# A change to a kernel

A Trainium2 kernel in raw Bass. Each change is traced through the code before it is run; then its result is given, and at the end why.

## The inputs

From the reference program:

~~~python
kernel_name = 'mk_gps_d1_gnn_r8_0c7856'
~~~

The reference program's inputs, by name, type and shape:

~~~text
x: float32 [1250, 1024]
src: int32 [40000]
dst: int32 [40000]
L0_gnn_W: float32 [1024, 1024]
L0_gnn_b: float32 [1024]
L0_mix_w_qkv: float32 [1024, 3072]
L0_mix_b_qkv: float32 [3072]
L0_mix_w_proj: float32 [1024, 1024]
L0_mix_b_proj: float32 [1024]
L0_ffn_w_gate: float32 [384, 1024]
L0_ffn_w_up: float32 [384, 1024]
L0_ffn_w_down: float32 [1024, 384]
~~~

## The kernel

This version passes the check below. Parts that the changes do not touch are left out, as marked.

~~~python
from contextlib import ExitStack
import concourse.bass as bass
from concourse import mybir
F32 = mybir.dt.float32
F32R = mybir.dt.float32r
F16 = mybir.dt.float16
BF16 = mybir.dt.bfloat16
I32 = mybir.dt.int32
ALU = mybir.AluOpType
ACT = mybir.ActivationFunctionType
AX = mybir.AxisListType
ds = bass.ds
# ... lines 13 to 16 left out
def gps_layer(nc, x, src, dst, w_gnn, b_gnn, w_qkv, b_qkv, w_proj, b_proj, w_gate, w_up, w_down, out):
    N, D = x.shape
    P = 125
    T = N // P
    KD = D // 128
    E = src.shape[0]
    Q = 4
    G = E // (P * Q)
    HC = 512
    NH, HD = 16, 64
    HK = HC // 2
    NPAIR = NH // 2
    I = w_up.shape[0]
    KI = I // 128
    CW = 418
    CS = (N - CW) // 2
    NC = 3
# ... lines 34 to 48 left out
    def pack(at, end, *tensors):
        made = []
        for name, shape, dt in tensors:
            made.append(place(name, shape, dt, at))
            at += size(shape, dt)
        assert at <= end, (tensors[0][0], at - end)
        return made
    RX = region(T * D * 4)
    R1 = region(T * D * 4)
    R2 = region(T * D * 4)
    RA = region(size([P, T, N], F32))
    RW = region(2 * KD * HC * 4)
    end = top[0]
# ... lines 62 to 73 stand in the diff
    (xTh, xTl, RK, L) = pack(R2, RW,
        ("xTh", [128, KD, N], F32R), ("xTl", [128, KD, N], F32R),
        ("RK", [128, 2, 2, HC], F32),
        ("L", [128, NPAIR // 2, 128], F32))
    (WAh, WAl) = pack(RW, end, ("WAh", [128, KD, HC], F32R), ("WAl", [128, KD, HC], F32R))
# ... lines 79 to 89 stand in the diff
        ("tmp", [P, 4, HK], F32))
    (Q0h, Q0l) = pack(RX, R1, ("Q0h", [128, NPAIR // 2, N], F32R), ("Q0l", [128, NPAIR // 2, N], F32R))
    (Q1h, Q1l) = pack(R1, R2, ("Q1h", [128, NPAIR // 2, N], F32R), ("Q1l", [128, NPAIR // 2, N], F32R))
    QS = [(Q0h, Q0l), (Q1h, Q1l)]
    (Q0u, Q0v) = pack(RX, R1, ("Q0u", [128, NPAIR // 2, N], F32), ("Q0v", [128, NPAIR // 2, N], F32))
    (Q1u, Q1v) = pack(R1, R2, ("Q1u", [128, NPAIR // 2, N], F32), ("Q1v", [128, NPAIR // 2, N], F32))
    QF = [(Q0u, Q0v), (Q1u, Q1v)]
    (MBh, MBl, xs, bp) = pack(R2, RA, ("MBh", [128, NPAIR, HC], F32R), ("MBl", [128, NPAIR, HC], F32R),
        ("xs", [P, 3, HC], F32), ("bp", [P, HC], F32))
    MS = [(place("MAh", [128, NPAIR, HC], F32R, RW), place("MAl", [128, NPAIR, HC], F32R, RW + KD * HC * 4)), (MBh, MBl)]
    Ar = place("Ar", [P, T, N], F32R, RA)
    X1 = place("X1", [P, T, D], F32, R2)
    HS = [pack(r, r + T * D * 4, (f"hs{n}h", [P, T, HC], F32R), (f"hs{n}l", [P, T, HC], F32R)) for n, r in enumerate((RX, R1))]
    hr = place("hr", [P, 8, HC], F32, RW)
    x2 = place("x2", [P, T, D], F32, RX)
# ... lines 105 to 111 left out
    ident = place("ident", [128, 128], F32)
    KVB = place("KVB", [128, NPAIR, 128], F32)
    mask = place("mask", [128, 128], F32)
    ones = place("ones", [128, 2], F32)
    b8 = place("b8", [KD, 128], F32, R2 + 16384)
    bq = place("bq", [128, KD], F32)
# ... lines 118 to 122 left out
    bnd = place("bnd", [1, 3 * T + 2], I32)
# ... lines 124 to 128 left out
    A_d = nc.dram_tensor("A_d", [N, N], F32, kind="Internal").ap()
    h_d = nc.dram_tensor("h_d", [N, D], F32, kind="Internal").ap()
    y_d = nc.dram_tensor("y_d", [N, D], F32, kind="Internal").ap()
    W_d = nc.dram_tensor("W_d", [3, 2, 128, 3 * D], F32, kind="Internal").ap()
    s1 = small[0:P, 0:T]; negm = small[0:P, T:2 * T]; s2 = small[0:P, 2 * T:3 * T]
    rstd = small[0:P, 3 * T:4 * T]; nmr = small[0:P, 4 * T:5 * T]
    deg = small[0:P, 5 * T:6 * T]; dis = small[0:P, 6 * T:7 * T]
    mhalf = small[0:P, 7 * T:8 * T]
    var2 = small[0:P, 8 * T:9 * T]; rstd2 = small[0:P, 9 * T:10 * T]
    nmr2 = small[0:P, 10 * T:11 * T]; m2 = small[0:P, 11 * T:12 * T]
    amax = small[:, 120:140]
    gmax = small[:, 140:150]
    sc = small[:, 150:170]
# ... lines 142 to 149 stand in the diff
        bank = [ctx.enter_context(nc.psum_tensor(f"bank{i}", [128, 512], F32)) for i in range(8)]
        def sem(name):
            return ctx.enter_context(nc.semaphore(name))
        s_consts = sem("consts")
        s_ld_e = sem("ld_e")
        s_ld_x = sem("ld_x")
        s_ld_bq = sem("ld_bq")
        s_ef = sem("ef")
        s_cmm_ready = sem("cmm_ready")
        s_e_tr = sem("e_tr")
        s_eT_ready = sem("eT_ready")
        s_rng_mm = sem("rng_mm")
# ... lines 162 to 168 stand in the diff
        s_self_loops = sem("self_loops")
        s_d_acc = sem("d_acc")
        s_a_st = sem("a_st")
        s_deg_mm = sem("deg_mm")
        s_deg_cp = sem("deg_cp")
        s_dmax = sem("dmax")
        s_dmax_all = sem("dmax_all")
        s_flag = sem("flag")
# ... lines 177 to 181 left out
        s_xn_ready = sem("xn_ready")
        s_tr_mm = sem("tr_mm")
        s_tr_hi = sem("tr_hi")
        s_tr_lo = sem("tr_lo")
# ... lines 186 to 191 left out
        s_f_st = sem("f_st")
# ... lines 193 to 202 left out
        s_sp_lo = sem("sp_lo")
        s_ld_bk = sem("ld_bk")
        s_kv_free = sem("kv_free")
        s_kv_mm = sem("kv_mm")
        s_kv_raw = sem("kv_raw")
        s_kv_er = sem("kv_er")
        s_kv_ready = sem("kv_ready")
        s_kvt_mm = sem("kvt_mm")
        s_kvt_a = sem("kvt_a")
        s_kvt_d = sem("kvt_d")
        s_q_mm = sem("q_mm")
        s_q_e = sem("q_e")
        s_q_r = sem("q_r")
# ... lines 216 to 223 left out
        s_m_mm = sem("m_mm")
# ... lines 225 to 237 left out
        s_ld_x1 = sem("ld_x1")
# ... lines 239 to 280 left out
        s_ld_k = [s_ld_k0, s_ld_k1]
# ... lines 282 to 285 left out
        def cols(h):
            return slice(HC * h, HC * (h + 1))
        def f32(t):
            return t.bitcast(F32)
        @block.sync
        def _(sp):
            wk = w_qkv.rearrange("(k p) n -> p k n", p=128)
            wp = w_proj.rearrange("(k p) n -> p k n", p=128)
            for i, e in enumerate((dst, src)):
                sp.dma_start(Ei[:, i, :], e.rearrange("(g p) -> g p", p=Q * P)).then_inc(s_ld_e, 16)
            sp.dma_start(b8[:], b_qkv[0:D].rearrange("(k p) -> k p", p=128)).then_inc(s_ld_bq, 16)
            sp.dma_start(X[:], x.rearrange("(t p) d -> p t d", p=P)).then_inc(s_ld_x, 16)
            sp.wait_ge(s_xn_ready, T)
            sp.dma_start(bg[:], b_gnn.partition_broadcast(P)).then_inc(s_ld_bg, 16)
            down = w_down.rearrange("(p a) i -> p (a i)", p=128)
            for n in range(GJ + FJ):
                f = n - GJ
                if f < 0:
                    to, rows = wr[:, n % 2, :], w_gnn[128 * n:128 * (n + 1), :]
                elif f < 3:
                    to, rows = fr[:, f % 2, :], down[:, D * f:D * (f + 1)]
# ... lines 307 to 312 stand in the diff
            sp.wait_ge(s_a_st, 16 * T)
            for n in range(32):
                c, kp = divmod(n, 4)
                if n >= 2 and n - 2 < 24:
                    sp.wait_ge(s_sp_lo, n - 1)
                elif n >= 2:
                    sp.wait_ge(s_m_mm, 2 * (n - 2 - 24 + 1))
                for half in range(2):
                    if c < 4:
                        w = wk[:, 2 * kp:2 * kp + 2, D * (1 + half) + HK * c:D * (1 + half) + HK * (c + 1)]
                    else:
                        c0 = HC * (c % 2) + HK * half
                        w = (wk if c < 6 else wp)[:, 2 * kp:2 * kp + 2, c0:c0 + HK]
                    sp.dma_start(RK[:, n % 2, :, HK * half:HK * (half + 1)], w).then_inc(s_ld_k[n % 2], 16)
                if n == 3:
                    sp.wait_ge(s_f_st, 32 * FJ)
                    sp.dma_start(bkv[:], b_qkv[D:3 * D].partition_broadcast(P)).then_inc(s_ld_bk, 16)
            xt = x.rearrange("(t p) d -> t p d", p=P)
            yt = y_d.rearrange("(t p) d -> t p d", p=P)
            ht = h_d.rearrange("(t p) d -> t p d", p=P)
            sp.wait_ge(s_q_mm, NQ)
            sp.dma_start(bp[:], b_proj[cols(0)].partition_broadcast(P)).then_inc(s_ld_bp, 16)
            for i in range(3):
                sp.dma_start(xs[:, i, :], xt[i][:, cols(0)]).then_inc(s_xs[i], 16)
            sp.wait_ge(s_m_mm, 2 * NPAIR)
            sp.dma_start(Ar[:].bitcast(F32), A_d.rearrange("(t p) n -> p t n", p=P)).then_inc(s_ld_a, 16)
            def gnn_features(n):
                if n >= 8:
                    sp.wait_ge(s_hs_lo, n - 7)
                sp.dma_start(hr[:, n % 8, :], ht[n % T][:, cols(n // T)]).then_inc(s_hr[n % 8], 16)
            for i in range(3, 2 * T):
                if i == T:
                    sp.wait_ge(s_p_ev, T)
                    sp.dma_start(bp[:], b_proj[cols(1)].partition_broadcast(P)).then_inc(s_ld_bp, 16)
                if i == T + 4:
                    sp.wait_ge(s_p_mm, T)
                    for n in range(4):
                        sp.wait_ge(s_hst[n], 16 * 5)
                    for n in range(8):
                        gnn_features(n)
                sp.wait_ge(s_ys[i % 3], 16 * (i // 3))
                sp.dma_start(xs[:, i % 3, :], xt[i % T][:, cols(i // T)]).then_inc(s_xs[i % 3], 16)
# ... lines 355 to 363 stand in the diff
            sp.wait_ge(s_xq_mm, 3 * KD)
            for part, t in enumerate((Wgh, Wgl)):
                sp.dma_start(f32(t[:].rearrange("p k n -> p (k n)")), W_d[1, part]).then_inc(s_ld_wg, 16)
            sp.wait_ge(s_u_mm, 2 * KI * NC)
            for part, t in enumerate((Wdh, Wdl)):
                sp.dma_start(f32(t[:].rearrange("p k n -> p (k n)")), W_d[0, part]).then_inc(s_ld_wd, 16)
            ot = out.rearrange("(t p) d -> t p d", p=P)
            for t in range(T):
                sp.wait_ge(s_dn_ev, 2 * (t + 1))
                sp.dma_start(ot[t], X1[:, t, :]).then_inc(s_stored, 16)
            sp.wait_ge(s_stored, 16 * T)
        @block.gpsimd
        def _(pool):
# ... lines 377 to 393 left out
            const(pool.affine_select(out=ident[:], in_=ident[:], compare_op=ALU.not_equal, fill=1.0, base=0, pattern=[[-1, 128]], channel_multiplier=1))
# ... lines 395 to 400 left out
            pool.wait_ge(s_consts, CONSTS)
            pool.wait_ge(s_sum2, T)
            pool.tensor_scalar(s2, s2, 1.0 / D, 1e-5, ALU.mult, ALU.add).then_inc(s_pchain, 1)
            pool.wait_ge(s_pchain, 1)
            pool.tensor_tensor(rstd, s2, mhalf, ALU.pow).then_inc(s_pchain, 1)
# ... lines 406 to 422 stand in the diff
            pool.partition_all_reduce(gmax[:, 8:9], gmax[:, 9:10], 128, bass.bass_isa.ReduceOp.max).then_inc(s_dmax_all, 1)
            ht = h_d.rearrange("(t p) d -> t p d", p=P)
            for i in range(2 * T):
                pool.wait_ge(s_h_b, i + 1)
                pool.dma_start(ht[i % T][:, cols(i // T)], hst[:, i % 4, :]).then_inc(s_hst[i % 4], 16)
                n = AFTER.get(i, 0)
                if n >= GJ:
                    f = n - GJ
                    pool.wait_ge(s_wt_hi, 2 * (n + 1))
                    pool.wait_ge(s_wt_lo, 2 * (n + 1))
                    for part, t in enumerate((FSh, FSl)):
                        if f < 3:
                            to = W_d[0, part][:, D * f:D * (f + 1)].rearrange("p (k n) -> p k n", n=128)
                        else:
                            w, a = divmod(f - 3, KI)
                            to = W_d[1 + w, part].rearrange("p (k n) -> p k n", n=I)[:, :, 128 * a:128 * (a + 1)]
                        pool.dma_start(to, f32(t[:])).then_inc(s_f_st, 16)
            def lows(i):
                half, c, m = i // (4 * NC), i // 4 % NC, i % 4
# ... lines 442 to 445 left out
            for i in range(NQ):
                half, c, m = i // (4 * NC), i // 4 % NC, i % 4
# ... lines 448 to 467 left out
        def _(act):
            act.wait_ge(s_ld_x, 16)
            act.wait_ge(s_consts, CONSTS)
            for t in range(T):
                act.activation(xn[:, t, :], X[:, t, :], ACT.Copy, accum_out=s1[:, t:t + 1]).then_inc(s_sum1, 1)
            act.wait_ge(s_sum1, T)
            act.activation(negm, s1, ACT.Copy, scale=-1.0 / D).then_inc(s_mean1, 1)
            act.wait_ge(s_mean1, 1)
            for t in range(T):
                act.activation(xn[:, t, :], X[:, t, :], ACT.Square, bias=negm[:, t:t + 1], accum_out=s2[:, t:t + 1]).then_inc(s_sum2, 1)
            act.wait_ge(s_rstd_ready, 1)
            for t in range(T):
                act.activation(xn[:, t, :], X[:, t, :], ACT.Identity, scale=rstd[:, t:t + 1], bias=nmr[:, t:t + 1]).then_inc(s_xn_ready, 1)
            for t in range(T):
                act.wait_ge(s_a_mm, t + 1)
# ... lines 483 to 495 stand in the diff
                    b = 4 * (u % 2)
                    ps = bank[4 + u % 4][:, :].rearrange("p (k n) -> p k n", n=128)
                    act.wait_ge(s_wt_mm, u + 1)
                    if n < GJ:
                        h, a = divmod(n, 4)
                        act.activation(WS[1 - h][0][:, b:b + 4, 128 * a:128 * (a + 1)], ps, ACT.Copy).then_inc(s_wt_hi, 1)
                    else:
                        if u % 2 == 0 and n > GJ:
                            act.wait_ge(s_f_st, 32 * (n - GJ))
                        act.activation(FSh[:, b:b + 4, :], ps, ACT.Copy).then_inc(s_wt_hi, 1)
            def split_high(n, to, waits):
                act.wait_ge(s_ld_k[n % 2], waits)
                act.activation(WS[to][0][:, 2 * (n % 4):2 * (n % 4) + 2, :], RK[:, n % 2, :, :], ACT.Copy).then_inc(s_sp_hi, 1)
# ... lines 509 to 517 left out
            with act.Fori(0, 2) as jj:
                for par in range(2):
                    j = jj * 2 + par
                    for t in range(T):
# ... lines 522 to 525 left out
                        if t % 2 == 1 and t < 8:
                            kp = t // 2
# ... lines 528 to 538 left out
            def finish_query(i):
                half, c, m = i // (4 * NC), i // 4 % NC, i % 4
# ... lines 541 to 544 left out
            def query_high(i):
                half, c, m = i // (4 * NC), i // 4 % NC, i % 4
# ... lines 547 to 550 left out
            for i in range(NQ):
                half, c, m = i // (4 * NC), i // 4 % NC, i % 4
# ... lines 553 to 590 left out
            for g in range(2):
                for i in range(KI):
                    for c in range(NC):
                        o = (CW - CS) * (c > 0)
                        act.wait_ge(s_u_mm, n + 1)
                        act.activation((up, gate)[g][:, i, CS * c + o:CS * c + CW], bank[n % 4][:, o:CW], ACT.Copy, scale=sc[:, 0:1]).then_inc(s_u_ev, 1)
# ... lines 597 to 600 left out
            for k in range(KI):
                act.activation(oh[:, k, :], gate[:, k, :], ACT.Copy, bias=-MAGIC).then_inc(s_o_hi, 1)
        @block.vector
        def _(dve):
            dve.wait_ge(s_ld_e, 16 * 2)
            dve.wait_ge(s_consts, CONSTS)
            for i in range(2):
                dve.tensor_copy(Ef[:, i, :], Ei[:, i, :]).then_inc(s_ef, 1)
            dve.wait_ge(s_ef, 2)
            dve.tensor_reduce(cmm[:, 0:1], Ef[:, 0, :], AX.X, ALU.min).then_inc(s_cmm_ready, 1)
            dve.tensor_reduce(cmm[:, 1:2], Ef[:, 0, :], AX.X, ALU.max).then_inc(s_cmm_ready, 1)
# ... lines 612 to 617 stand in the diff
            dve.scalar_tensor_tensor(out=ov[:], in0=bank[1][0:T, 0:G], scalar=tb[:, 0:1], in1=ovt[:], op0=ALU.is_ge, op1=ALU.mult).then_inc(s_rng_ready, 1)
            dve.wait_ge(s_rng_ready, 2)
            dve.tensor_tensor(rev[:], ov[:], rev[:], ALU.mult).then_inc(s_rng_ready, 1)
            dve.tensor_tensor(gp1[:], ov[:], gp1[:], ALU.mult).then_inc(s_rng_ready, 1)
            dve.wait_ge(s_rng_ready, 4)
            dve.tensor_reduce(tl[:, 0:1], rev[:], AX.X, ALU.max).then_inc(s_rng_ready, 1)
            dve.tensor_reduce(tl[:, 1:2], gp1[:], AX.X, ALU.max).then_inc(s_rng_ready, 1)
            dve.wait_ge(s_rng_ready, 6)
            dve.tensor_scalar(tl[:, 2:3], tl[:, 0:1], -1.0, float(G), ALU.mult, ALU.add).then_inc(s_rng_ready, 1)
            dve.wait_ge(s_rng_ready, 7)
            dve.tensor_scalar(tl[:, 3:4], tl[:, 2:3], float(G - 2), None, ALU.min).then_inc(s_rng_ready, 1)
            dve.wait_ge(s_rng_ready, 8)
            dve.tensor_scalar(tl[:, 4:5], tl[:, 3:4], 2.0, None, ALU.add).then_inc(s_rng_ready, 1)
# ... lines 631 to 637 left out
            dve.tensor_tensor(ov[0:1, 0:T], ovt[0:1, 0:T], ovt[0:1, T:2 * T], ALU.subtract).then_inc(s_rng_ready, 1)
            dve.tensor_copy(bnd[0:1, T:3 * T], ovt[0:1, T:3 * T]).then_inc(s_bnd_ready, 1)
            dve.wait_ge(s_rng_ready, 13)
            dve.tensor_scalar(bnd[0:1, 0:T], ov[0:1, 0:T], float(G), None, ALU.add).then_inc(s_bnd_ready, 1)
            dve.wait_ge(s_bnd_ready, 2)
            dve.sem_inc(s_oh_free, Q)
            dve.sem_inc(s_a_ev, 2)
            dve.sem_inc(s_kvt_a, 4)
            dve.sem_inc(s_kvt_d, 2)
            dve.wait_ge(s_eT_ready, 2)
            with dve.Fori(0, T) as t:
                first = dve.value_load(bnd[0:1, ds(t, 1)], min_val=0, max_val=2 * G)
                begin = dve.value_load(bnd[0:1, ds(t + T, 1)], min_val=0, max_val=G * T)
                last = dve.value_load(bnd[0:1, ds(t + 2 * T, 1)], min_val=2, max_val=G * T)
                with dve.Fori(begin, last) as step:
# ... lines 653 to 675 stand in the diff
                i.then_inc(s_fq, 1)
                dve.wait_ge(s_fq, cq[0])
            def quantise_weight(n):
                w = fr[:, n % 2, :]
                w3 = w.rearrange("p (b e) -> p b e", e=BLK)
                dve.wait_ge(s_ld_j[n % 2], 16 * (n // 2 + 1))
                link(dve.tensor_reduce(wmx[:, 0, :], w3, AX.X, ALU.max, apply_absolute_value=True))
                link(dve.tensor_scalar(wmx[:, 0, :], wmx[:, 0, :], 1.0 / WMAX, FLOOR, ALU.mult, ALU.max))
                link(dve.reciprocal(wmx[:, 1, :], wmx[:, 0, :]))
                link(dve.tensor_tensor(w3, w3, wmx[:, 1, :].unsqueeze(2).to_broadcast([128, NB, BLK]), ALU.mult))
                link(dve.tensor_scalar(w, w, MAGIC, MAGIC, ALU.add, ALU.subtract))
                link(dve.tensor_scalar(w, w, WMAX, -WMAX - 1.0, ALU.min, ALU.max))
                link(dve.tensor_tensor(w3, w3, wmx[:, 0, :].unsqueeze(2).to_broadcast([128, NB, BLK]), ALU.mult))
            def low(n):
                for u in (2 * n, 2 * n + 1):
# ... lines 691 to 693 left out
                    if n < GJ:
                        h, a = divmod(n, 4)
                        at = (slice(0, 128), slice(b, b + 4), slice(128 * a, 128 * (a + 1)))
                        dve.tensor_tensor(WS[1 - h][1][at], ps, f32(WS[1 - h][0][at]), ALU.subtract).then_inc(s_wt_lo, 1)
                    else:
                        if u % 2 == 0 and n > GJ:
                            dve.wait_ge(s_f_st, 32 * (n - GJ))
                        dve.tensor_tensor(FSl[:, b:b + 4, :], ps, f32(FSh[:, b:b + 4, :]), ALU.subtract).then_inc(s_wt_lo, 1)
            def split_low(n, to):
                at = (slice(0, 128), slice(2 * (n % 4), 2 * (n % 4) + 2), slice(0, HC))
                dve.wait_ge(s_sp_hi, n + 1)
                dve.tensor_tensor(WS[to][1][at], RK[:, n % 2, :, :], f32(WS[to][0][at]), ALU.subtract).then_inc(s_sp_lo, 1)
            dve.wait_ge(s_ld_bg, 16)
            for n in range(4):
                low(n)
            for i in range(2 * T):
                h = i // T
                dve.wait_ge(s_h_mm, i + 1)
# ... lines 712 to 717 stand in the diff
                    if GJ <= n + 1 < GJ + FJ:
                        quantise_weight(n + 1)
                if i in SPLIT0:
                    split_low(SPLIT0[i], 1)
            dve.wait_ge(s_ld_bk, 16)
            dve.wait_ge(s_h_b, 2 * T)
            dve.sem_inc(s_kv_free, 5)
            dve.sem_inc(s_kv_ready, 2)
            with dve.Fori(0, 2) as jj:
                for par in range(2):
                    j = jj * 2 + par
                    for t in range(T + 1):
                        if t < T:
                            dve.wait_ge(s_kv_mm, j * T + t + 1)
                            dve.tensor_tensor(KV[:, t, 0:HK], bank[t % 5][0:P, 0:HK], bkv[:, ds(j * HK, HK)], ALU.add)
                            dve.tensor_tensor(KV[:, t, HK:HC], bank[t % 5][0:P, HK:HC], bkv[:, ds(j * HK + D, HK)], ALU.add).then_inc(s_kv_raw, 1)
# ... lines 734 to 738 left out
                        if t % 2 == 1 and t < 8:
                            kp = t // 2
# ... lines 741 to 748 left out
            def invert(i):
                half, c, m = i // (4 * NC), i // 4 % NC, i % 4
# ... lines 751 to 756 left out
            for i in range(NQ):
                half, c, m = i // (4 * NC), i // 4 % NC, i % 4
# ... lines 759 to 773 left out
            for i in range(2 * NPAIR):
                h, p = divmod(i, NPAIR)
                dve.wait_ge(s_m_hi, i + 1)
                dve.tensor_tensor(MS[h][1][:, p, :], bank[i % 4][:, :], f32(MS[h][0][:, p, :]), ALU.subtract).then_inc(s_m_lo, 1)
            for i in range(2 * T):
# ... lines 779 to 781 left out
                dve.tensor_tensor(xs[:, i % 3, :], bank[4 + i % 4][0:P, :], xs[:, i % 3, :], ALU.add).then_inc(s_p_x, 1)
# ... lines 783 to 785 left out
                dve.tensor_tensor(xs[:, i % 3, :], xs[:, i % 3, :], bp[:], ALU.add).then_inc(s_p_ev, 1)
            def features_low(n):
                h, t = divmod(n, T)
                dve.wait_ge(s_hs_hi, n + 1)
                dve.scalar_tensor_tensor(out=HS[h][1][:, t, :], in0=hr[:, n % 8, :], scalar=dis[:, t:t + 1], in1=f32(HS[h][0][:, t, :]), op0=ALU.mult, op1=ALU.subtract).then_inc(s_hs_lo, 1)
# ... lines 791 to 799 stand in the diff
                dve.scalar_tensor_tensor(out=X1[:, t, cols(h)], in0=bank[i % 4][0:P, :], scalar=dis[:, t:t + 1], in1=X1[:, t, cols(h)], op0=ALU.mult, op1=ALU.add).then_inc(s_g_ev, 1)
                if h == 1:
                    dve.wait_ge(s_g_ev, T + t + 1)
                    if t >= 1:
                        dve.wait_ge(s_bn2, 2 * t)
                    for q in range(2):
                        dve.bn_stats(bst[:, q, :], X1[:, t, cols(q)]).then_inc(s_st2, 1)
# ... lines 807 to 810 left out
                    dve.tensor_scalar(var2[:, t:t + 1], bag[:, 1:2], 1e-5, None, ALU.add).then_inc(s_bn2, 1)
                    if t >= 1:
                        dve.wait_ge(s_x2_ready, t)
                        dve.tensor_reduce(amax[0:P, t - 1:t], x2[:, t - 1, :], AX.X, ALU.max, apply_absolute_value=True).then_inc(s_x2_max, 1)
# ... lines 815 to 873 left out
            dve.sem_inc(s_o_q, 1)
            for k in range(KI):
                dve.wait_ge(s_o_hi, k + 1)
                dve.scalar_tensor_tensor(out=ol[:, k, :], in0=gate[:, k, :], scalar=MAGIC, in1=f32(oh[:, k, :]), op0=ALU.subtract, op1=ALU.subtract).then_inc(s_o_lo, 1)
            for t in range(T):
                for h in range(2):
                    n = 2 * t + h
                    at = X1[:, t, :].rearrange("r (p a) -> r a p", a=KD)[:, 4 * h:4 * h + 4, :]
                    dve.wait_ge(s_dn_mm, n + 1)
                    dve.scalar_tensor_tensor(out=at, in0=bank[n % 4][0:P, :].rearrange("r (a p) -> r a p", a=4), scalar=sc[0:P, 8:9], in1=at, op0=ALU.mult, op1=ALU.add).then_inc(s_dn_ev, 1)
        @block.tensor
        def _(pe):
            pe.wait_ge(s_consts, CONSTS)
            pe.wait_ge(s_ef, 2)
# ... lines 888 to 894 stand in the diff
            m.then_inc(s_rng_mm, 1)
            pe.wait_ge(s_rng_ready, 11)
            pe.matmul(bank[2][0:1, 0:T], tl[:, 3:4], ident[0:T, 0:T], start=True, stop=True)
            pe.matmul(bank[2][0:1, T:2 * T], tl[:, 6:7], U[:], start=True, stop=True)
            pe.matmul(bank[2][0:1, 2 * T:3 * T], tl[:, 6:7], U[:], start=True, stop=False)
            pe.matmul(bank[2][0:1, 2 * T:3 * T], tl[:, 6:7], ident[0:T, 0:T], start=False, stop=True).then_inc(s_row_mm, 1)
            pe.wait_ge(s_bnd_ready, 2)
            with pe.Fori(0, T // 2) as tt:
                for par in range(2):
                    t = tt * 2 + par
                    begin = pe.value_load(bnd[0:1, ds(t + T, 1)], min_val=0, max_val=G * T)
                    last = pe.value_load(bnd[0:1, ds(t + 2 * T, 1)], min_val=2, max_val=G * T)
                    pe.wait_ge(s_a_ev, t + 1)
                    for b, (a, w) in enumerate(AW):
# ... lines 909 to 927 stand in the diff
                for k in range(count):
                    for left, right in terms:
# ... lines 930 to 947 stand in the diff
                    rows = wr[:, n % 2, :]
                else:
                    pe.wait_ge(s_fq, 7 * (n - GJ + 1))
                    rows = fr[:, n % 2, :]
                for u in (2 * n, 2 * n + 1):
                    if u >= 4:
                        pe.wait_ge(s_wt_lo, u - 3)
                    for q in range(4):
                        b = 4 * (u % 2) + q
                        m = pe.transpose(bank[4 + u % 4][:, 128 * q:128 * (q + 1)], rows[:, 128 * b:128 * (b + 1)], ident[:])
# ... lines 958 to 964 stand in the diff
                    pe.wait_ge(s_wt_lo, 8 * (h + 1))
                if i >= 4:
                    pe.wait_ge(s_h_b, i - 3)
                Wh, Wl = WS[1 - h]
                product(bank[i % 4][0:P, :], (
                    (lambda k: xTh[:, k, P * t:P * (t + 1)], lambda k: Wh[:, k, :]),
                    (lambda k: xTh[:, k, P * t:P * (t + 1)], lambda k: Wl[:, k, :]),
                    (lambda k: xTl[:, k, P * t:P * (t + 1)], lambda k: Wh[:, k, :])), KD).then_inc(s_h_mm, 1)
# ... lines 973 to 998 stand in the diff
            def denominators(i):
                half, c, m = i // (4 * NC), i // 4 % NC, i % 4
                o = (CW - CS) * (c > 0)
                pe.wait_ge(s_l_ready, 4 * (half + 1))
                pe.wait_ge(s_q_ready, i + 1)
# ... lines 1004 to 1022 stand in the diff
                h, p = divmod(i, NPAIR)
                n = 24 + i // 2
                if i % 2 == 0:
                    pe.wait_ge(s_ld_k[n % 2], 32 * (n // 2 + 1))
                if i >= 4:
                    pe.wait_ge(s_m_lo, i - 3)
                pe.matmul(bank[i % 4][:, :], KVB[:, p, :], RK[:, n % 2, p % 2, :], start=True, stop=True).then_inc(s_m_mm, 1)
            pe.wait_ge(s_q_lo, NQ)
            pe.wait_ge(s_m_lo, 2 * NPAIR)
            for i in range(2 * T):
                h, t = divmod(i, T)
# ... lines 1034 to 1071 left out
            for g in range(2):
                Wh, Wl = ((Wuh, Wul), (Wgh, Wgl))[g]
# ... lines 1074 to 1087 left out
            Wh, Wl = [w[:].rearrange("p k n -> p (k n)").rearrange("p (a b n) -> p a b n", b=KI, n=128) for w in (Wdh, Wdl)]
# ... lines 1089 to 1114 left out
~~~

## The check

Each version is built for the chip and then run in the instruction-level simulator with its race detector on. The run must end, and the outputs must be finite and agree with the reference within bounds. A version can fail by a data race, a semaphore race, a deadlock, NaN or inf, wrong values, a read of memory that it has not written, or a refusal by the build. The simulator fills memory that was never written with NaN and refuses most reads of bytes that still belong to an earlier tile. The race detector takes semaphore waits and drains, with what follows from them, as order. Queue order serves between TensorE's matmuls and transposes, except in the row-tile case below; on another engine it does not order a compute instruction's write after an earlier compute instruction's read, whatever the distance. It also counts as data races, when nothing orders them, two engines on one PSUM bank and 32-partition quadrant, reads included; two matmuls from different row tiles of one tiling mode into one bank and quadrant; and two Pool instructions in which different Q7 cores both read or both write the same 16 partitions, the cores being counted from each operand's start partition. A wait on an engine's compute instruction covers its earlier compute instructions. Most reads of SBUF or PSUM bytes last written under another tensor's name are refused, padding included.

## Change 1, to the kernel above

~~~diff
--- before.py
+++ after.py
@@ -62,12 +62,12 @@
     Q1 = R2 + 2 * KD * N * 4
     X = place("X", [P, T, D], F32, RX)
     xn = place("xn", [P, T, D], F32, R1)
-    (Dacc, Ei, Ef) = pack(R2, RA,
-        ("Dacc", [P, N], F32),
+    (Ei, Ef) = pack(R2, RA,
         ("Ei", [G, 2, Q * P], I32), ("Ef", [G, 2, Q * P], F32))
     Ac = place("Ac", [P, T, N], F32, RA)
-    (S1H, D1H, iota16, eT, gp1, rev, ov, ovt, zrow, zerob) = pack(RW, end,
+    (S1H, D1H, dif, iota16, eT, gp1, rev, ov, ovt, zrow, zerob) = pack(RW, end,
         ("S1H", [P, Q, N], BF16), ("D1H", [P, Q, 128], BF16),
+        ("dif", [P, Q, P], F16),
         ("iota16", [P, N], F16), ("eT", [P, G, 2, Q], F32),
         ("gp1", [T, G], F32), ("rev", [T, G], F32), ("ov", [T, G], F32), ("ovt", [T, G], F32),
         ("zrow", [P, 418], BF16), ("zerob", [P, 128], BF16))
@@ -79,11 +79,12 @@
     (WBh, WBl, hst) = pack(R1, R2, ("WBh", [128, KD, HC], F32R), ("WBl", [128, KD, HC], F32R),
         ("hst", [P, 4, HC], F32))
     WS = [(WAh, WAl), (WBh, WBl)]
-    (wr, bg, fr, FSh, FSl) = pack(RX, R1,
+    (wr, bg, fr, FSh, FSl, Dacc) = pack(RX, R1,
         ("wr", [128, 2, D], F32),
         ("bg", [P, D], F32),
         ("fr", [128, 2, D], F32),
-        ("FSh", [128, KD, 128], F32R), ("FSl", [128, KD, 128], F32R))
+        ("FSh", [128, KD, 128], F32R), ("FSl", [128, KD, 128], F32R),
+        ("Dacc", [P, N], F32))
     (KV, bkv, tmp) = pack(RX, R1,
         ("KV", [P, T, HC], F32),
         ("bkv", [P, 2 * D], F32),
@@ -142,8 +143,8 @@
     CONSTS = 18
     GJ = 8
     FJ = 9
-    AFTER = {i: 4 + i for i in range(GJ + FJ - 4)}
-    SPLIT0 = {GJ + FJ - 4 + i: i for i in range(4)}
+    AFTER = dict(zip((0, 2, 3, 5, 6, 8, 9, 11, 12, 13, 15, 16, 17), range(4, GJ + FJ)))
+    SPLIT0 = {10: 0, 14: 1, 18: 2, 19: 3}
     NQ = 2 * NC * 4
     ctx = ExitStack()
     with ctx:
@@ -162,7 +163,9 @@
         s_rng_ready = sem("rng_ready")
         s_row_mm = sem("row_mm")
         s_bnd_ready = sem("bnd_ready")
-        s_oh_ready = sem("oh_ready")
+        s_src_ready = sem("src_ready")
+        s_dst_ready = sem("dst_ready")
+        s_dif_ready = sem("dif_ready")
         s_oh_free = sem("oh_free")
         s_a_mm = sem("a_mm")
         s_a_ev = sem("a_ev")
@@ -307,6 +310,10 @@
                 else:
                     w, a = divmod(f - 3, KI)
                     to, rows = fr[:, f % 2, :], (w_gate, w_up)[w][128 * a:128 * (a + 1), :]
+                if n == 2:
+                    for t in range(T):
+                        sp.wait_ge(s_self_loops, t + 1)
+                        sp.dma_start(A_d[P * t:P * (t + 1), :], Ac[:, t, :]).then_inc(s_a_st, 16)
                 if n >= 2:
                     sp.wait_ge(s_wt_mm, 2 * (n - 1))
                 sp.dma_start(to, rows).then_inc(s_ld_j[n % 2], 16)
@@ -355,9 +362,13 @@
             for n in range(3):
                 sp.wait_ge(s_ys[n], 16 * ((2 * T + 2 - n) // 3))
             sp.wait_ge(s_p_mm, 2 * T)
-            sp.dma_start(X1[:], y_d.rearrange("(t p) d -> p t d", p=P)).then_inc(s_ld_x1, 16)
-            for n in range(8, 2 * T):
+            yp = y_d.rearrange("(t p) d -> p t d", p=P)
+            gnn_features(8)
+            gnn_features(9)
+            sp.dma_start(X1[:, :, cols(0)], yp[:, :, cols(0)]).then_inc(s_ld_x1, 16)
+            for n in range(10, 2 * T):
                 gnn_features(n)
+            sp.dma_start(X1[:, :, cols(1)], yp[:, :, cols(1)]).then_inc(s_ld_x1, 16)
             sp.wait_ge(s_hs_lo, 2 * T)
             for part, t in enumerate((Wuh, Wul)):
                 sp.dma_start(f32(t[:].rearrange("p k n -> p (k n)")), W_d[2, part]).then_inc(s_ld_wu, 16)
@@ -406,17 +417,36 @@
             pool.wait_ge(s_pchain, 2)
             pool.wait_ge(s_mean1, 1)
             pool.tensor_tensor(nmr, negm, rstd, ALU.mult).then_inc(s_rstd_ready, 1)
-            for t in range(T):
+            pool.wait_ge(s_xn_ready, T)
+            pool.memset(Dacc[:], 0.0).then_inc(s_d_acc, 1)
+            pool.wait_ge(s_bnd_ready, 2)
+            pool.wait_ge(s_eT_ready, 2)
+            pool.sem_inc(s_dst_ready, Q)
+            def targets(t):
+                first = pool.value_load(bnd[0:1, ds(t, 1)], min_val=0, max_val=2 * G)
+                begin = pool.value_load(bnd[0:1, ds(t + T, 1)], min_val=0, max_val=G * T)
+                last = pool.value_load(bnd[0:1, ds(t + 2 * T, 1)], min_val=2, max_val=G * T)
+                with pool.Fori(begin, last) as step:
+                    g = pool.snap(nc.s_assert_within(step + first - G, 0, G - 1, skip_runtime_bounds_check_because='the steps of a tile take groups from its first to its last'))
+                    pool.wait_ge(s_dst_ready, step * Q + Q)
+                    pool.tensor_tensor(dif[:], iota16[:, ds(t * P, P)].unsqueeze(1).to_broadcast([P, Q, P]), eT[:, ds(g, 1), 0, :].rearrange("p a q -> p (a q)").unsqueeze(2).to_broadcast([P, Q, P]), ALU.subtract).then_inc(s_dif_ready, 1)
+                    pool.wait_ge(s_dif_ready, step + 1)
+                    for q in range(Q):
+                        pool.wait_ge(s_oh_free, step * Q + q + 1)
+                        pool.wait_ge(s_eT_ready, 2)
+                        pool.tensor_scalar(D1H[:, q, 0:P], dif[:, q, :], 0.0, None, ALU.is_equal).then_inc(s_dst_ready, 1)
+            def accumulate(t):
                 pool.wait_ge(s_a_ev, t + 3)
-                own = Ac[:, t, P * t:P * (t + 1)]
+                own = Ac[:, ds(t, 1), ds(P * t, P)].rearrange("p a n -> p (a n)")
                 pool.tensor_tensor(own, own, ident[0:P, 0:P], ALU.add).then_inc(s_self_loops, 1)
                 pool.wait_ge(s_self_loops, t + 1)
-                pool.dma_start(A_d[P * t:P * (t + 1), :], Ac[:, t, :]).then_inc(s_a_st, 16)
-                if t == 0:
-                    pool.tensor_copy(Dacc[:], Ac[:, 0, :]).then_inc(s_d_acc, 1)
-                else:
-                    pool.wait_ge(s_d_acc, t)
-                    pool.tensor_tensor(Dacc[:], Dacc[:], Ac[:, t, :], ALU.add).then_inc(s_d_acc, 1)
+                pool.wait_ge(s_d_acc, t + 1)
+                pool.tensor_tensor(Dacc[:], Dacc[:], Ac[:, ds(t, 1), :].rearrange("p a n -> p (a n)"), ALU.add).then_inc(s_d_acc, 1)
+            targets(0)
+            with pool.Fori(1, T) as t:
+                targets(t)
+                accumulate(t - 1)
+            accumulate(T - 1)
             pool.wait_ge(s_deg_cp, 2)
             pool.tensor_tensor(dis, deg, mhalf, ALU.pow).then_inc(s_dis_ready, 1)
             pool.wait_ge(s_dmax, 1)
@@ -483,13 +513,12 @@
                 for b, (a, w) in enumerate(AW):
                     i = act.activation(Ac[:, t, a:a + w], bank[3 * (t % 2) + b][0:P, 0:w], ACT.Copy)
                 i.then_inc(s_a_ev, 1)
-            act.wait_ge(s_deg_mm, 1)
             n = 0
             for k in range(KD):
                 for a in range(0, T, 4):
                     w = P * min(4, T - a)
                     act.wait_ge(s_tr_mm, n + 1)
-                    act.activation(xTh[:, k, P * a:P * a + w], bank[n % 4][:, 0:w], ACT.Copy).then_inc(s_tr_hi, 1)
+                    act.activation(xTh[:, k, P * a:P * a + w], bank[(6 + n) % 8][:, 0:w], ACT.Copy).then_inc(s_tr_hi, 1)
                     n += 1
             def high(n):
                 for u in (2 * n, 2 * n + 1):
@@ -612,6 +641,7 @@
             dve.wait_ge(s_e_tr, 1)
             for i in range(2):
                 dve.tensor_copy(eT[:, :, i, :], bank[6 + i][0:P, 0:Q * G].rearrange("p (q g) -> p g q", q=Q)).then_inc(s_eT_ready, 1)
+            dve.tensor_copy(bq[:], bank[7][:, Q * G:Q * G + KD]).then_inc(s_deg_cp, 1)
             dve.wait_ge(s_rng_mm, 1)
             dve.tensor_scalar(ovt[:], bank[0][0:T, 0:G], tb[:, 1:2], None, ALU.is_le).then_inc(s_rng_ready, 1)
             dve.wait_ge(s_rng_ready, 1)
@@ -653,23 +683,19 @@
                     g = dve.snap(nc.s_assert_within(step + first - G, 0, G - 1, skip_runtime_bounds_check_because='the steps of a tile take groups from its first to its last'))
                     for q in range(Q):
                         dve.wait_ge(s_oh_free, step * Q + q + 1)
-                        dve.tensor_scalar(D1H[:, q, 0:P], iota16[:, ds(t * P, P)], eT[:, ds(g, 1), 0, q], None, ALU.is_equal)
-                        dve.tensor_scalar(S1H[:, q, :], iota16[:], eT[:, ds(g, 1), 1, q], None, ALU.is_equal).then_inc(s_oh_ready, 1)
-            dve.wait_ge(s_deg_mm, 1)
-            dve.tensor_copy(deg, bank[6][0:P, 0:T]).then_inc(s_deg_cp, 1)
-            dve.tensor_copy(bq[:], bank[7][:, 0:KD]).then_inc(s_deg_cp, 1)
-            dve.wait_ge(s_deg_cp, 2)
-            dve.tensor_reduce(gmax[0:P, 9:10], deg, AX.X, ALU.max).then_inc(s_dmax, 1)
+                        dve.tensor_scalar(S1H[:, q, :], iota16[:], eT[:, ds(g, 1), 1, q], None, ALU.is_equal).then_inc(s_src_ready, 1)
             dve.wait_ge(s_a_st, 16 * T)
             n = 0
             for k in range(KD):
                 for a in range(0, T, 4):
                     w = P * min(4, T - a)
                     dve.wait_ge(s_tr_hi, n + 1)
-                    dve.tensor_tensor(xTl[:, k, P * a:P * a + w], bank[n % 4][:, 0:w], f32(xTh[:, k, P * a:P * a + w]), ALU.subtract).then_inc(s_tr_lo, 1)
+                    dve.tensor_tensor(xTl[:, k, P * a:P * a + w], bank[(6 + n) % 8][:, 0:w], f32(xTh[:, k, P * a:P * a + w]), ALU.subtract).then_inc(s_tr_lo, 1)
                     n += 1
-            dve.wait_ge(s_dmax_all, 1)
-            dve.tensor_copy(bnd[0:1, 3 * T:3 * T + 1], gmax[0:1, 8:9]).then_inc(s_flag, 1)
+            dve.wait_ge(s_deg_mm, 1)
+            dve.tensor_copy(deg, bank[0][0:P, 0:T]).then_inc(s_deg_cp, 1)
+            dve.wait_ge(s_deg_cp, 2)
+            dve.tensor_reduce(gmax[0:P, 9:10], deg, AX.X, ALU.max).then_inc(s_dmax, 1)
             cq = [0]
             def link(i):
                 cq[0] += 1
@@ -712,6 +738,9 @@
                 if i >= 4:
                     dve.wait_ge(s_hst[i % 4], 16 * (i // 4))
                 dve.tensor_tensor(hst[:, i % 4, :], bank[i % 4][0:P, :], bg[:, cols(h)], ALU.add).then_inc(s_h_b, 1)
+                if i == 0:
+                    dve.wait_ge(s_dmax_all, 1)
+                    dve.tensor_copy(bnd[0:1, 3 * T:3 * T + 1], gmax[0:1, 8:9]).then_inc(s_flag, 1)
                 if i in AFTER:
                     n = AFTER[i]
                     low(n)
@@ -791,9 +820,10 @@
             dve.wait_ge(s_dis_ready, 1)
             for n in range(T):
                 features_low(n)
-            dve.wait_ge(s_ld_x1, 16)
             for i in range(2 * T):
                 h, t = divmod(i, T)
+                if t == 0:
+                    dve.wait_ge(s_ld_x1, 16 * (h + 1))
                 if h == 0:
                     features_low(T + t)
                 dve.wait_ge(s_g_mm, i + 1)
@@ -888,7 +918,8 @@
             for i in range(2):
                 for q in range(Q):
                     m = pe.transpose(bank[6 + i][0:P, G * q:G * (q + 1)], Ef[:, i, P * q:P * (q + 1)], ident[0:G, 0:G])
-            m.then_inc(s_e_tr, 1)
+            pe.wait_ge(s_ld_bq, 16)
+            pe.transpose(bank[7][:, Q * G:Q * G + KD], b8[:], ident[0:KD, 0:KD]).then_inc(s_e_tr, 1)
             pe.wait_ge(s_cmm_ready, 2)
             for i in range(2):
                 m = pe.matmul(bank[i][0:T, 0:G], cmm[:, i:i + 1].to_broadcast([G, T]), ident[0:G, 0:G], start=True, stop=True)
@@ -909,19 +940,14 @@
                         pe.matmul(bank[3 * par + b][0:P, 0:w], zerob[:, 0:P], zrow[:, 0:w], start=True, stop=False, skip_group_check=True)
                     with pe.Fori(begin, last) as step:
                         for q in range(Q):
-                            pe.wait_ge(s_oh_ready, step * Q + q + 1)
+                            pe.wait_ge(s_dst_ready, step * Q + q + Q + 1)
+                            pe.wait_ge(s_src_ready, step * Q + q + 1)
                             for b, (a, w) in enumerate(AW):
                                 m = pe.matmul(bank[3 * par + b][0:P, 0:w], D1H[:, q, 0:P], S1H[:, q, a:a + w], start=False, stop=False, skip_group_check=True)
                             m.then_inc(s_oh_free, 1)
                     for b, (a, w) in enumerate(AW):
                         m = pe.matmul(bank[3 * par + b][0:P, 0:2], zerob[:, 0:P], zrow[:, 0:2], start=False, stop=True, skip_group_check=True)
                     m.then_inc(s_a_mm, 1)
-            pe.wait_ge(s_d_acc, T)
-            pe.wait_ge(s_ld_bq, 16)
-            for t in range(T):
-                m = pe.matmul(bank[6][0:P, t:t + 1], Dacc[:, P * t:P * (t + 1)], ones[0:P, 0:1], start=True, stop=True)
-            m = pe.transpose(bank[7][:, 0:KD], b8[:], ident[0:KD, 0:KD])
-            m.then_inc(s_deg_mm, 1)
             def product(to, terms, count):
                 last = len(terms) * count - 1
                 n = 0
@@ -930,18 +956,23 @@
                         m = pe.matmul(to, left(k), right(k), start=(n == 0), stop=(n == last))
                         n += 1
                 return m
-            pe.wait_ge(s_a_ev, T + 2)
             pe.wait_ge(s_xn_ready, T)
             n = 0
             for k in range(KD):
                 for a in range(0, T, 4):
-                    if n >= 4:
-                        pe.wait_ge(s_tr_lo, n - 3)
+                    if n in (2, 5):
+                        pe.wait_ge(s_a_ev, T + 1 + n // 5)
+                    if n >= 8:
+                        pe.wait_ge(s_tr_lo, n - 7)
                     for t in range(a, min(a + 4, T)):
-                        m = pe.transpose(bank[n % 4][:, P * (t - a):P * (t - a + 1)], xn[:, t, 128 * k:128 * (k + 1)], ident[0:P, 0:P])
+                        m = pe.transpose(bank[(6 + n) % 8][:, P * (t - a):P * (t - a + 1)], xn[:, t, 128 * k:128 * (k + 1)], ident[0:P, 0:P])
                     m.then_inc(s_tr_mm, 1)
                     n += 1
-            pe.wait_ge(s_deg_cp, 2)
+            pe.wait_ge(s_tr_lo, n)
+            pe.wait_ge(s_d_acc, T + 1)
+            for t in range(T):
+                m = pe.matmul(bank[0][0:P, t:t + 1], Dacc[:, P * t:P * (t + 1)], ones[0:P, 0:1], start=True, stop=True)
+            m.then_inc(s_deg_mm, 1)
             def transposed_weights(n):
                 if n < GJ:
                     pe.wait_ge(s_ld_j[n % 2], 16 * (n // 2 + 1))
@@ -958,7 +989,7 @@
                     m.then_inc(s_wt_mm, 1)
             for n in range(4):
                 transposed_weights(n)
-            pe.wait_ge(s_tr_lo, 3 * KD)
+            pe.wait_ge(s_deg_cp, 2)
             for i in range(2 * T):
                 h, t = divmod(i, T)
                 if t == 0:
@@ -973,26 +1004,46 @@
                 if i in AFTER:
                     transposed_weights(AFTER[i])
             pe.wait_ge(s_wt_lo, 2 * (GJ + FJ))
-            with pe.Fori(0, 2) as jj:
-                for par in range(2):
-                    j = jj * 2 + par
-                    Wh, Wl = WS[1 - par]
+            def kv_tiles(j, tiles):
+                Wh, Wl = WS[1 - j % 2]
+                for t in tiles:
                     pe.wait_ge(s_sp_lo, j * 4 + 4)
+                    pe.wait_ge(s_kv_free, j * T + t + 1)
+                    product(bank[t % 5][0:P, :], (
+                        (lambda k: xTh[:, k, P * t:P * (t + 1)], lambda k: Wh[:, k, :]),
+                        (lambda k: xTh[:, k, P * t:P * (t + 1)], lambda k: Wl[:, k, :]),
+                        (lambda k: xTl[:, k, P * t:P * (t + 1)], lambda k: Wh[:, k, :])), KD).then_inc(s_kv_mm, 1)
+            def kv_products(j):
+                pe.wait_ge(s_kv_ready, (j + 1) * T + 2)
+                pe.wait_ge(s_kvt_a, j * 4 + 4)
+                pe.wait_ge(s_kvt_d, j * 2 + 2)
+                for pr in range(2):
                     for t in range(T):
-                        pe.wait_ge(s_kv_free, j * T + t + 1)
-                        product(bank[t % 5][0:P, :], (
-                            (lambda k: xTh[:, k, P * t:P * (t + 1)], lambda k: Wh[:, k, :]),
-                            (lambda k: xTh[:, k, P * t:P * (t + 1)], lambda k: Wl[:, k, :]),
-                            (lambda k: xTl[:, k, P * t:P * (t + 1)], lambda k: Wh[:, k, :])), KD).then_inc(s_kv_mm, 1)
-                    pe.wait_ge(s_kv_ready, (j + 1) * T + 2)
-                    pe.wait_ge(s_kvt_a, j * 4 + 4)
-                    pe.wait_ge(s_kvt_d, j * 2 + 2)
-                    for pr in range(2):
-                        for t in range(T):
-                            pe.matmul(bank[5 + pr][:, 0:128], KV[:, t, HK + 128 * pr:HK + 128 * (pr + 1)], KV[:, t, 128 * pr:128 * (pr + 1)], start=(t == 0), stop=(t == T - 1))
-                        for t in range(T):
-                            m = pe.matmul(bank[5 + pr][:, 128:129], KV[:, t, 128 * pr:128 * (pr + 1)], ones[0:P, 0:1], start=(t == 0), stop=(t == T - 1))
-                    m.then_inc(s_kvt_mm, 1)
+                        pe.matmul(bank[5 + pr][:, 0:128], KV[:, t, HK + 128 * pr:HK + 128 * (pr + 1)], KV[:, t, 128 * pr:128 * (pr + 1)], start=(t == 0), stop=(t == T - 1))
+                    for t in range(T):
+                        m = pe.matmul(bank[5 + pr][:, 128:129], KV[:, t, 128 * pr:128 * (pr + 1)], ones[0:P, 0:1], start=(t == 0), stop=(t == T - 1))
+                m.then_inc(s_kvt_mm, 1)
+            def query_tile(i):
+                half, c, m = i // (4 * NC), i // 4 % NC, i % 4
+                Wh, Wl = WS[1 - half]
+                if i % (4 * NC) == 0:
+                    pe.wait_ge(s_sp_lo, 20 + 4 * half)
+                if i >= 4:
+                    pe.wait_ge(s_q_r, i - 3)
+                product(bank[m][:, 0:CW], (
+                    (lambda k: Wh[:, k, 128 * m:128 * (m + 1)], lambda k: xTh[:, k, CS * c:CS * c + CW]),
+                    (lambda k: Wh[:, k, 128 * m:128 * (m + 1)], lambda k: xTl[:, k, CS * c:CS * c + CW]),
+                    (lambda k: Wl[:, k, 128 * m:128 * (m + 1)], lambda k: xTh[:, k, CS * c:CS * c + CW])), KD).then_inc(s_q_mm, 1)
+            kv_tiles(0, range(2))
+            for j in range(4):
+                kv_tiles(j, range(2, T))
+                if j < 3:
+                    kv_tiles(j + 1, range(2))
+                else:
+                    pe.wait_ge(s_kv_free, 4 * T + 2)
+                    query_tile(0)
+                    query_tile(1)
+                kv_products(j)
             pe.wait_ge(s_kvt_d, 10)
             pe.wait_ge(s_kvt_a, 20)
             pe.wait_ge(s_kv_free, 4 * T + 5)
@@ -1004,19 +1055,10 @@
                 if i >= 2:
                     pe.wait_ge(s_q_dp, i - 1)
                 pe.matmul(bank[4 + i % 2][:, o:CW], L[:, m, :], QF[half][0][:, m, CS * c + o:CS * c + CW], start=True, stop=True).then_inc(s_q_den, 1)
-            for i in range(NQ):
-                half, c, m = i // (4 * NC), i // 4 % NC, i % 4
-                Wh, Wl = WS[1 - half]
-                if i % (4 * NC) == 0:
-                    pe.wait_ge(s_sp_lo, 20 + 4 * half)
-                if i >= 4:
-                    pe.wait_ge(s_q_r, i - 3)
-                product(bank[m][:, 0:CW], (
-                    (lambda k: Wh[:, k, 128 * m:128 * (m + 1)], lambda k: xTh[:, k, CS * c:CS * c + CW]),
-                    (lambda k: Wh[:, k, 128 * m:128 * (m + 1)], lambda k: xTl[:, k, CS * c:CS * c + CW]),
-                    (lambda k: Wl[:, k, 128 * m:128 * (m + 1)], lambda k: xTh[:, k, CS * c:CS * c + CW])), KD).then_inc(s_q_mm, 1)
-                if i >= 1:
-                    denominators(i - 1)
+            for i in range(1, NQ):
+                if i >= 2:
+                    query_tile(i)
+                denominators(i - 1)
             denominators(NQ - 1)
             pe.wait_ge(s_q_r, NQ)
             for i in range(2 * NPAIR):
~~~

### Trace

1. The hunks in order.
 - `Dacc` leaves R2 for RX behind `FSl`; `dif` [P,Q,P] F16 joins the RW pack.
 - `AFTER` and `SPLIT0` get new keys.
 - `s_oh_ready` becomes `s_src_ready`, `s_dst_ready`, `s_dif_ready`.
 - SP stores the A tiles at weight step n == 2; X1 loads in two halves on `s_ld_x1`.
 - Pool builds `D1H` through `dif` and sums `Dacc` from a memset.
 - ACT drops its `s_deg_mm` wait, and the transposes use banks (6+n)%8.
 - DVE copies `bq` early, reads `deg` from bank 0 and writes the flag inside the feature loop.
 - PE moves the b8 transpose, the degree matmuls and the waits; kv and query tiles interleave.

Sizes: `small` has 12T = 120 columns before `amax`, so T = 10 and N = 1250. NH*HD = 1024 = D, so KD = 8.

2. Space. RX holds 40960 bytes. The pack is 8192+4096+8192+4096+4096+5000 = 33672, which fits. `Dacc` covers bytes 28672 to 33672, inside `X`. Pool's `pool.wait_ge(s_xn_ready, T)` stands before the memset, so ACT's reads of `X` are over. The memset writes all of `Dacc` under its own name. RW growth is 1024 bytes (`dif`'s 1000 rounded up), and the following offsets stay multiples of 4.

3. Pool one-hot. Does `dif` get overwritten while still read? Step 0 waits `s_dst_ready` >= 4, given by `pool.sem_inc(s_dst_ready, Q)`. Step 1 waits 8, which is 4 plus the four `D1H` writes of step 0. The write to `dif` then increments `s_dif_ready`, and `wait_ge(s_dif_ready, step + 1)` orders its readers. `D1H[q]` waits `s_oh_free` step*4+q+1 with 4 given by DVE, so PE's previous read is finished. PE waits `step * Q + q + Q + 1`, exactly that write. Differences are integers below 2048 in magnitude, exact in F16. All operands are SBUF, legal on Pool. This closes.

4. Ac and `Dacc`. `xTl` lies at R2+40000 to R2+80000, over Ac tiles 0 to 7. DVE waits `s_a_st` 160, which needs `s_self_loops` 10. The add of tile 9's self loop follows `s_d_acc` >= 9 in `accumulate(8)`, so the reads of tiles 0 to 7 are done. `RK` overlaps tiles 7 to 9, but SP reaches it only behind waits on `s_wt_mm`, which PE raises after `s_d_acc` 11 (1 memset plus 10 adds). This closes.

5. PSUM. Transpose n=0,1 use banks 6,7; DVE's reads of these precede `s_bnd_ready` 2. n=2 takes bank 0 with `s_a_ev` 11 (2 plus tiles 0 to 8). n=5 takes bank 3 with `s_a_ev` 12. n=8 waits `s_tr_lo` 1. The degree matmuls in bank 0 follow `s_tr_lo` 24, and `s_deg_cp` 2 precedes the feature products there. b8 is read before ACT can write `xTh`, through `s_tr_mm`. No fault.

6. X1 halves. Could `wait_ge(s_ld_x1, 16)` be met by a mix of both DMAs? The Trainium skill's DMA page warns about two in-flight DMAs on one semaphore. The second DMA follows `gnn_features(19)`, which waits `s_hs_lo` 12. That value comes from `features_low(11)` at DVE i=1, behind the i=0 wait for 16. The two are never in flight together before that wait passes.

7. The schedule dictionaries. `AFTER` now is {0:4, 2:5, 3:6, 5:7, 6:8, 8:9, 9:10, 11:11, 12:12, 13:13, 15:14, 16:15, 17:16}. `SPLIT0` is {10:0, 14:1, 18:2, 19:3}. WB is last read at i=9, and DVE at i=10 has waited `s_h_mm` 11, so the destination is free on DVE's side. Is the source, `RK[:, 0]`, loaded by then?

8. DVE at i=10: it adds and raises `s_h_b` to 11. 10 is not in `AFTER`. Then `split_low(0, 1)` runs `dve.wait_ge(s_sp_hi, n + 1)`, that is 1. Only `split_high` raises `s_sp_hi` in the printed lines, and `split_high(0)` begins with `act.wait_ge(s_ld_k[n % 2], waits)`. The `waits` value is in a left-out call, but `s_ld_k[0]` is raised only by SP's `RK` loads.

9. SP issues `RK` n=0 after the whole loop `for n in range(GJ + FJ)`, 17 trips. Each trip with n >= 2 does `sp.wait_ge(s_wt_mm, 2 * (n - 1))`. Trip 16 needs 30, meaning units 0 to 29, so `transposed_weights(0..14)`. By `AFTER`, n=14 is issued by PE after product i=15.

10. Can PE reach i=15 while DVE stands at i=10? Product i waits `s_h_b` i-3. With `s_h_b` = 11 it gets through i=14 at most, and i=15 needs 12, which DVE gives only at i=11. That alone closes a cycle: DVE i=10, then ACT `split_high(0)`, then SP `RK` load, then `s_wt_mm` 30, then PE i=15, then `s_h_b` 12, then DVE i=11.

11. PE in fact stops sooner. `transposed_weights(12)` at i=12 waits `s_fq` 7*(12-8+1) = 35. Quantising 12 is done by DVE after `low(11)` at i=11. At i=10 DVE has done `AFTER[9]` = 10 and quantised 11, so `s_fq` is 28. PE halts with `s_wt_mm` = 24 (n=0 to 11). SP then sits at trip 14, needing 26.

12. Is this true of the earlier dictionaries as well? There `AFTER` ran i=0..12 to n=4..16, so n=14 came at i=10, and `SPLIT0` began at i=13. DVE at i=13 had already given `s_h_b` 14, and all weight rows were issued. `RK` could load, so that version had no cycle. The move of the first split to i=10, ahead of n=14 at i=15, creates it.

13. Could another increment free DVE? `s_sp_hi` has no other raiser in the printed lines, and the split could not legitimately precede its source's load. `s_a_st` is complete long before. SP's own queue order cannot put the `RK` DMA ahead of its earlier waits, because the sequencer performs waits before dispatch.

14. Kv and query interleave, briefly. `kv_tiles(j + 1, range(2))` writes banks 0 and 1 behind `s_kv_free`, and the query tiles wait `s_kv_free` 4T+2 first. This part is reached only after the stall.

15. Weighing. The one-hot handoff, the region moves, the bank rotation and the X1 split all close. The cycle in steps 8 to 11 depends on no timing and comes before any output is written. The forecast is that the run stops for ever in the feature loop at DVE i=10.

Verdict before the run: it deadlocks (chance of passing: 4 in 100).

### Result

The version deadlocked.

~~~text
DeadlockException: Deadlock detected!
simulate(): machine quiescent with 7 timeline(s) still parked — deadlock:
  Core 0: PE waits for DVE, DVE waits for ACT, ACT waits for SP, SP waits for PE.
  The program has branches, so an instruction said to be still to come may never run.
  Core 0: PE is stuck at I-3975 (EventSemaphore, just before kernel.py:988): fq (Sem148) is 28 and must be >= 35. DVE I-2061 (TensorReduce, kernel.py:708) would add 1, but comes 6 instructions after I-2051, where DVE is stuck; 34 more instructions would add to it.
  Core 0: DVE is stuck at I-2051 (TensorTensor, kernel.py:731): sp_hi (Sem151) is 0 and must be >= 1. ACT I-1085 (Activation, kernel.py:537) would add 1, but ACT is stuck at it; 15 more instructions would add to it.
  Core 0: ACT is stuck at I-1085 (Activation, kernel.py:537): ld_k0 (Sem149) is 0 and must be >= 32. SP I-196 (DMACopy, kernel.py:333) would add 16, but comes 3 instructions after I-190, where SP is stuck; 31 more instructions would add to it.
  Core 0: SP is stuck at I-190 (DMACopy, kernel.py:319): wt_mm (Sem138) is 24 and must be >= 26. PE I-3979 (Matmult, kernel.py:988) would add 1, but comes 4 instructions after I-3975, where PE is stuck; 9 more instructions would add to it.
  Core 0: PL is stuck at I-684 (DMACopy, kernel.py:457): h_b (Sem143) is 11 and must be >= 12. DVE I-2054 (TensorTensor, kernel.py:740) would add 1, but comes 2 instructions after I-2051, where DVE is stuck; 8 more instructions would add to it.
~~~

## Trying a fix

Steps 8 to 11 found this: sp_hi 0 is split 0 at DVE i=10, fq 28 against 35 is weight 12, wt_mm 24 against 26 is SP's trip 14. The first split must follow quantising weight 14 at i=13.

~~~diff
--- before.py
+++ after.py
@@ -145,5 +145,5 @@
     FJ = 9
     AFTER = dict(zip((0, 2, 3, 5, 6, 8, 9, 11, 12, 13, 15, 16, 17), range(4, GJ + FJ)))
-    SPLIT0 = {10: 0, 14: 1, 18: 2, 19: 3}
+    SPLIT0 = {14: 0, 17: 1, 18: 2, 19: 3}
     NQ = 2 * NC * 4
     ctx = ExitStack()
~~~

With DVE halted at i=14, s_h_b is 15 and s_fq 49, so PE passes product 15 and weight 14; s_wt_mm reaches 30 and SP loads RK 0 and 1. Loads 2 and 3 need only s_sp_lo 1 and 2. Trip 17 holds low(16) and split 1, in that order. ACT's left-out loop likely follows the dictionary. Later sections, not yet run, hold the remaining risk, chiefly the kv interleave. Chance of passing: 80 in 100.

The patched version passed the check.

The run confirms that the patch cures the ring; the patched version was not run on a chip. It gives up the first split's place at i=10: splits 0 and 1 move to i=14 and i=17, the latter shared with weight 16. The cause's "must follow quantising weight 14" holds only while SP keeps the `RK` loads behind its weight loop; loading `RK` 0 inside that loop, ahead of trip 14's wait, is another place to mend. The forecast guessed at ACT's left-out loop.

## Why change 1 failed

The rule comes from the code's own waits: a split may stand in a trip only if each wait ahead of its `RK` load on SP is met by what has been done before that split, DVE's own work included, or by what the other engines can still do with DVE halted there. Before the change `AFTER` ended at i=12 and the first split came at i=13, so SP's last weight wait, 30, was met from PE's i=10. A chip would hang too: the Trainium skill's hang page names unsatisfiable semaphore waits as a cause, and its DMA page says waits are taken on the issuing sequencer before dispatch.

The trace in hindsight. Steps 8 to 11 decided it and hold. Step 8 left the value of `waits` open in a left-out call; the message gives 32, and the ring needed only that the wait be above zero. The first run stopped before the lines that steps 6 and 14 cover. The patched version ran through those lines unchanged and passed, which supports both steps, for the simulator only.

To carry over. When a schedule table moves a consumer earlier in a loop, find the load that feeds it on its issuing queue, and check that every wait ahead of that load is met by work done before the consumer's new place, its own engine's included, or by work that the other engines can still do while it waits there.
